# A change to a kernel

A Trainium2 kernel in raw Bass. Each change is traced through the code before it is run; then its result is given, and at the end why.

## The inputs

The reference program's inputs, by name, type and shape:

~~~text
x: float32 [625, 1024]
src: int32 [10625]
dst: int32 [10625]
edge_type_8: int32 [10625]
edge_weight: float32 [10625]
L0_gnn_W: float32 [1024, 1024]
L0_mix_Wq: float32 [1024, 1024]
L0_mix_Wk: float32 [1024, 1024]
L0_mix_Wv: float32 [1024, 1024]
L0_mix_proj: float32 [1024, 256]
L0_ffn_router_w: float32 [1024, 16]
L0_ffn_router_b: float32 [16]
L0_ffn_w_gate: float32 [16, 1024, 1408]
L0_ffn_w_up: float32 [16, 1024, 1408]
L0_ffn_w_down: float32 [16, 1408, 1024]
L0_ffn_sw_gate: float32 [1024, 1408]
L0_ffn_sw_up: float32 [1024, 1408]
L0_ffn_sw_down: float32 [1408, 1024]
L1_gnn_weight: float32 [8, 1024, 1024]
L1_gnn_root: float32 [1024, 1024]
L1_gnn_bias: float32 [1024]
L1_gnn_w_gate: float32 [2048, 1024]
L1_gnn_b_gate: float32 [1024]
L1_mix_Wqkv: float32 [1024, 3072]
L1_mix_bqkv: float32 [3072]
L1_mix_Wout: float32 [1024, 1024]
L1_mix_bout: float32 [1024]
L1_mix_omega: float32 [64, 256]
L1_ffn_w_router: float32 [1024, 8]
L1_ffn_w1: float32 [8, 1024, 64]
L1_ffn_w3: float32 [8, 1024, 64]
L1_ffn_w2: float32 [8, 64, 1024]
L1_ffn_ws1: float32 [1024, 64]
L1_ffn_ws3: float32 [1024, 64]
L1_ffn_ws2: float32 [64, 1024]
~~~

## The kernel

This version passes the check below. Parts that the changes do not touch are left out, as marked.

~~~python
import concourse.bass as bass
from concourse import mybir
ALU = mybir.AluOpType
ACT = mybir.ActivationFunctionType
F32 = mybir.dt.float32
F32R = mybir.dt.float32r
BF16 = mybir.dt.bfloat16
I32 = mybir.dt.int32
U32 = mybir.dt.uint32
U16 = mybir.dt.uint16
AX = mybir.AxisListType.X
N, D, T, TP = 625, 1024, 5, 125
NT, H = 628, 314
KD = D // 128
EC = 85
NCH, NBK = 123, 40
# ... lines 17 to 24 left out
        self.name, self.sem, self.step, self.n, self.at = name, nc.alloc_semaphore(name), step, 0, {}
    def up(self, *keys):
        self.n += self.step
        for k in keys:
            self.at[k] = self.n
        return self.sem, self.step
class Quiet:
# ... lines 32 to 36 left out
    def snap(self, *a, **k):
        return 0
# ... lines 39 to 41 left out
    def wait_ge(self, sig, *key):
        v = sig.n if not key else sig.at.get(key[0], 0) if self.counting else sig.at[key[0]]
        if v > self.had.get(sig.name, 0):
            self.e.wait_ge(sig.sem, v)
            self.had[sig.name] = v
class Banks:
    def __init__(self, nc):
        self.ps = nc.alloc_psum_tensor("ps", [128, 8, 512], F32)
        self.emptied = [Sig(nc, f"bank{b}_emptied") for b in range(8)]
        self.begin()
    def begin(self):
        self.next, self.held, self.group, self.need, self.outs = 0, set(), {}, {}, {}
# ... lines 54 to 56 left out
        for key, got in self.group.items():
# ... lines 58 to 62 left out
    def take(self, key, n=1, wide=1):
        got, at = [], self.next
        for i in range(8):
            b = (self.next + i) % 8
            if len(got) == n:
                break
            if b in self.held or (wide == 2 and (b % 2 or b + 1 in self.held)):
                continue
            got.append(b)
            at = (b + wide) % 8
        assert len(got) == n, key
        self.next = at
        self.need[key] = [[self.last[b + j] for j in range(wide) if self.last[b + j]] for b in got]
        for i, b in enumerate(got):
            for j in range(wide):
                self.last[b + j] = (self.emptied[b], ("all", key, i))
        self.group[key] = got
        return got
    def before(self, key, i=None):
        return self.need[key][i] if i is not None else [x for y in self.need[key] for x in y]
    def out(self, key, i=0, tag=None):
        self.outs.setdefault((key, i), []).append(tag)
        return self.emptied[self.group[key][i]].sem, 1
    def done(self, key, i=0, tag=None):
        return self.emptied[self.group[key][i]], (key, i, tag)
    def empty(self, key, i=0):
        return self.emptied[self.group[key][i]], ("all", key, i)
    def one(self, b, rows=128, a=0, n=512):
        return self.ps[0:rows, b, a:a + n]
    def two(self, b, rows=slice(0, 128)):
        return self.ps[rows, b:b + 2, 0:H]
    def halves(self, b, rows=128):
        return [self.one(b, rows, 0, H), self.one(b + 1, rows, 0, H)]
class Chunk:
    def __init__(self, key, src, n, region, keep=None, pool=False):
        self.key, self.src, self.n, self.region, self.keep, self.pool = key, src, n, region, keep, pool
class Weights:
    def __init__(self, m):
        self.m, self.all, self.of = m, [], {}
    def add(self, key, src, n, region, **how):
        self.of[key] = len(self.all)
        self.all.append(Chunk(key, src, n, region, **how))
    def place(self, raws, rings):
        for r in range(3):
            mine = [c for c in self.all if c.region == r]
            was, held, slot = {}, {}, 0
# ... lines 109 to 129 left out
        self.nc, self.base, self.size = nc, (nc.sbuf_base + 31) // 32 * 32, size
        nc.alloc_sbuf_tensor("slab", [128, size // 4], F32)
    def at(self, name, off, n, dt=F32):
        assert off % 32 == 0 and off + n * (2 if dt in (BF16, U16) else 4) <= self.size, (name, off, n)
        return self.nc.alloc_sbuf_tensor_at(name, [128, n], dt, offset=self.base + off)[:, :]
def mm(e, out, l, r, start, stop):
    return e.matmul(out, l, r, start=start, stop=stop, skip_group_check=True)
# ... lines 137 to 142 left out
def tt(e, out, x, y, op):
    return e.tensor_tensor(out, x, y, op)
def ts(e, out, x, s1, s2, op0, op1=None):
    return e.tensor_scalar(out, x, s1, s2, op0) if op1 is None else e.tensor_scalar(out, x, s1, s2, op0, op1)
def stt(e, out, x, s, y, op0, op1):
    return e.scalar_tensor_tensor(out=out, in0=x, scalar=s, in1=y, op0=op0, op1=op1)
def lo_of(e, lo, src, hi):
    return e.tensor_tensor(lo, src, hi.bitcast(F32), ALU.subtract)
def rows(ap, k):
    return ap.rearrange("p (t d) -> p t d", t=k)
def two(ap):
    return ap.rearrange("p (i n) -> p i n", i=2)
def W2(a, lo, hi, half):
    return a[lo * 128:hi * 128, half * 512:(half + 1) * 512].rearrange("(k p) c -> p k c", p=128)
class Program:
    def __init__(self, nc, a, out):
        self.nc, self.a, self.out = nc, a, out
        self.memory(nc)
        m = self.m
# ... lines 162 to 168 stand in the diff
        self.sigs = {}
        self.units = []
        for f0 in range(0, FB, 2):
            fbs = list(range(f0, min(f0 + 2, FB)))
# ... lines 173 to 175 left out
        self.x = m["x"][0:TP, :]
# ... lines 177 to 183 stand in the diff
        self.oR1 = o; o += 2 * 5120 * 4
        self.oR2 = o; o += 2 * 5024 * 4 + 64
        self.oR3 = o; o += 40352
        self.oX = o; o += 5120 * 4
# ... lines 188 to 191 left out
        def at(name, off, n, dt=F32):
            m[name] = M.at(name, off, n, dt)
# ... lines 194 to 196 left out
        R1, R2, R3, U, W = self.oR1, self.oR2, self.oR3, self.oU, self.oW
# ... lines 198 to 222 left out
        for i in range(2):
            at(f"od{i}", U + 12576 + i * 2528, NT, F32R)
            for j, n in enumerate(("lc", "lh", "ll")):
                at(f"{n}{i}", (U + 17632 if i == 0 else R3 + 12544) + j * 512, 128, F32R)
        at("soh", R2, NBK * EC, BF16)
        at("ssc", R2 + 6816, NBK * EC, BF16)
# ... lines 229 to 244 stand in the diff
        at("xin", R1, 1024)
        pair("xe0", R3, KD * C0)
        pair("xe1", R3 + 6272, KD * C0)
        pair("heT", R3 + 12544, FB * C0)
# ... lines 249 to 290 left out
        def small(name, n, dt=F32):
            at(name, o[0], n, dt)
            o[0] += (n * (2 if dt == BF16 else 4) + 31) // 32 * 32
# ... lines 294 to 299 left out
        small("zrow", 128)
        small("ones", 128, F32R)
# ... lines 302 to 317 stand in the diff
        small("dat", EC * 4)
        small("bkr", NCH + 1)
        at("ei", R2 + 27776, 3 * EC, I32)
        for n in ("kvf0", "kvf1"):
            at(n, S1, 256)
            S1 += 1024
# ... lines 324 to 330 stand in the diff
        small("r1", T)
        small("r2", T)
        small("nrm", T)
# ... lines 334 to 346 left out
    def s(self, name):
        if name not in self.sigs:
            self.sigs[name] = Sig(self.nc, name)
        return self.sigs[name]
    def landed(self, name):
        name = "landed_" + name
        if name not in self.sigs:
            self.sigs[name] = Sig(self.nc, name, 16)
        return self.sigs[name]
    def weights(self):
        a, m = self.a, self.m
        W = self.W = Weights(m)
# ... lines 359 to 495 left out
    def gpsimd(self, e):
        q = Line(e, self.counting)
# ... lines 498 to 508 stand in the diff
        e.dma_start(m["w"][0:TP, :], a["edge_weight"].rearrange("(p c) -> p c", p=TP)).then_inc(*self.landed("edge_weight").up(0))
        e.dma_start(m["bcol"], a["bcol"]).then_inc(*self.landed("bcol").up(0))
        e.dma_start(m["tri"], a["tri"]).then_inc(*self.landed("tri").up(0))
# ... lines 512 to 517 stand in the diff
                q.wait_ge(self.s("x_plus_xn"), T - 1)
                q.wait_ge(self.landed("placed"), 2 * T - 1)
            elif c.region:
                key = self.last0 if c.region == 1 else self.last1
                q.wait_ge(self.s("product"), key)
                q.wait_ge(*self.low(key))
            dst = c.at.rearrange("p (k c) -> p k c", k=c.src.shape[1]) if len(c.src.shape) == 3 else c.at
            e.dma_start(dst, c.src).then_inc(*self.landed(c.raw).up(c.key))
# ... lines 526 to 534 left out
    def a_high(self, q, key):
        for c in self.W.due(key, self.split):
            q.wait_ge(self.landed(c.raw), c.key)
            self.a_place(q, c)
            q.e.activation(c.hi, c.at, ACT.Copy).then_inc(*self.s("high").up(c.key))
            self.split += 1
# ... lines 541 to 550 left out
    def v_low(self, q, key):
        for c in self.W.due(key, self.split):
            if not c.pool:
                q.wait_ge(self.s("high"), c.key)
                lo_of(q.e, c.lo, c.at, c.hi).then_inc(*self.s("low").up(c.key))
            self.split += 1
# ... lines 557 to 566 left out
    def t_pair(self, q, key):
        b, = self.ps.take(key, 1, 2)
# ... lines 569 to 584 stand in the diff
            for j in range(min(2, nk - 2 * i)):
                k = 2 * i + j
                if ready:
                    q.wait_ge(*ready(k))
                for t in range(T):
                    if k == 0:
                        for emptied in self.ps.before(group, t):
                            q.wait_ge(*emptied)
                    c = slice(j * 512, (j + 1) * 512)
# ... lines 594 to 608 stand in the diff
        self.xd = self.ps.done(group, T - 1)
    def v_stats(self, q, L, t, c):
        o = self.m["st"][0:TP, t * 12 + c * 6:t * 12 + c * 6 + 6]
        i = self.m["x"][0:TP, t * D + c * 512:t * D + (c + 1) * 512]
        q.e.bn_stats(o, i).then_inc(*self.s("stats").up((L, t, c)))
        self.stats_at = (L, t, c)
    def t_features(self, q):
        e, m, ps = q.e, self.m, self.ps
        for n in ("Wk", "Wq"):
            bs = ps.take(n, 4)
# ... lines 619 to 621 left out
            for o in range(KD):
# ... lines 623 to 630 left out
                for k in range(KD):
                    R = [(m["proj_h"][:, k * 256:(k + 1) * 256], m["proj_l"][:, k * 256:(k + 1) * 256])]
# ... lines 633 to 636 left out
        e, m, ps = q.e, self.m, self.ps
        tot = m["ssc"][0:TP, EC - 1:NBK * EC:EC]
        b, = ps.take("counts", 1)
        for emptied in ps.before("counts"):
# ... lines 641 to 662 left out
        e, m, S = q.e, self.m, self.s("sorted")
# ... lines 664 to 764 left out
        self.xd = self.s("stats"), self.stats_at
    def p_sort(self, q):
# ... lines 767 to 781 left out
        for c in range(EC):
            to = bass.IndirectOffsetOnAxis(ap=m["idx"][0:TP, c:c + 1].bitcast(U32), axis=0)
# ... lines 784 to 797 left out
        e, ps = q.e, self.ps
        buf, _ = self.layernorm_of(L)
# ... lines 800 to 809 left out
        e, m, ps = q.e, self.m, self.ps
# ... lines 811 to 825 left out
        e, m, ps = q.e, self.m, self.ps
        buf, keep = self.layernorm_of(L)
        S = self.s("deviation")
# ... lines 829 to 881 left out
        m, ps = self.m, self.ps
# ... lines 883 to 894 left out
        e, m, ps = q.e, self.m, self.ps
        S = self.s("mix0_sums")
# ... lines 897 to 924 left out
        bs = ps.take("kv", 4)
        for emptied in ps.before("kv"):
# ... lines 927 to 936 left out
        for emptied in ps.before("zs"):
# ... lines 938 to 957 left out
        e, m, ps = q.e, self.m, self.ps
        for (group, h, _, x0, x1, hi, _) in self.elu_pieces():
# ... lines 960 to 978 left out
        keys = [(*p[0], p[1]) for p in self.elu_pieces()]
# ... lines 980 to 982 left out
        e, m, ps = q.e, self.m, self.ps
        for (group, h, src, x0, x1, hi, lo) in self.elu_pieces():
# ... lines 985 to 1021 left out
        self.xd = ps.done(("num", 1), T - 1)
    def t_adjacency(self, q):
        e, m, ps = q.e, self.m, self.ps
# ... lines 1025 to 1037 left out
        e, m, ps = q.e, self.m, self.ps
# ... lines 1039 to 1050 left out
        e, m, ps, regs = q.e, self.m, self.ps, self.regs
# ... lines 1052 to 1135 left out
        e, m, ps = q.e, self.m, self.ps
# ... lines 1137 to 1180 left out
        e, m, ps, S = q.e, self.m, self.ps, self.s("routed")
# ... lines 1182 to 1191 left out
            ins = ts(e, lt, src, m["bcol"][:, 32:33], None, ALU.add) if R == 0 else e.tensor_copy(lt, src)
# ... lines 1193 to 1234 left out
        e, m, S = q.e, self.m, self.s("routed")
# ... lines 1236 to 1247 left out
        e, m, ps, S = q.e, self.m, self.ps, self.s("routed")
# ... lines 1249 to 1300 left out
        e, m, ps = q.e, self.m, self.ps
# ... lines 1302 to 1318 left out
        e, m, ps = q.e, self.m, self.ps
# ... lines 1320 to 1342 left out
        e, m, ps = q.e, self.m, self.ps
# ... lines 1344 to 1372 left out
        ps, xin = self.ps, self.m["xin"]
        bs = ps.take(("enter", x), 2)
        for emptied in ps.before(("enter", x)):
# ... lines 1376 to 1381 left out
        ps = self.ps
        bs = ps.take((n, x), 3)
        for emptied in ps.before((n, x)):
# ... lines 1385 to 1394 left out
        ps = self.ps
        bs = ps.take(("turn", x), 3)
        for emptied in ps.before(("turn", x)):
# ... lines 1398 to 1403 left out
    def t_down(self, q, x):
        ps = self.ps
        bs = ps.take(("down", x), 2)
        for emptied in ps.before(("down", x)):
# ... lines 1408 to 1410 left out
        for f in range(FB):
            hi, lo = self.t_chunk(q, ("wd", x, f))
            L = tuple(self.m["heT_" + j][:, f * C0:(f + 1) * C0] for j in "hl")
# ... lines 1414 to 1417 left out
        e, m, ps = q.e, self.m, self.ps
# ... lines 1419 to 1463 left out
    def a_entered(self, q, x, j):
        hi, _, src = self.entered(x, j)
# ... lines 1466 to 1471 left out
    def v_entered(self, q, x, j):
        hi, lo, src = self.entered(x, j)
# ... lines 1474 to 1479 left out
    def a_turned(self, q, x, j):
        hi, _, src = self.turned(x, j)
# ... lines 1482 to 1485 left out
    def v_turned(self, q, x, j):
        hi, lo, src = self.turned(x, j)
# ... lines 1488 to 1500 left out
        e, m, ps = q.e, self.m, self.ps
# ... lines 1502 to 1545 left out
        m, ps = self.m, self.ps
# ... lines 1547 to 1562 left out
    def p_experts(self, q):
# ... lines 1564 to 1566 left out
        for i in range(2 * T):
            q.wait_ge(self.s("normalized"), (1, i // 2))
            to = bass.IndirectOffsetOnAxis(ap=m["sdi"][0:TP, i:i + 1].bitcast(U32), axis=0)
# ... lines 1570 to 1577 left out
        q.wait_ge(self.s("product"), ("wd", E0 - 1, FB - 1))
# ... lines 1579 to 1581 left out
        for i in range(2 * T):
            if i > 6:
                q.wait_ge(self.s("combined"), i - 7)
            of = bass.IndirectOffsetOnAxis(ap=m["sgi"][0:TP, i:i + 1].bitcast(U32), axis=0)
# ... lines 1586 to 1632 stand in the diff
        q.wait_ge(S)
        tt(e, slot, slot, same[:, 1:NCH + 1], ALU.mult).then_inc(*S.up())
# ... lines 1635 to 1665 stand in the diff
        q.wait_ge(*self.T_ready(2))
        self.t_trn(q, ("qkv", 8))
        self.t_trn(q, ("qkv", 0))
# ... lines 1669 to 1682 stand in the diff
            q.wait_ge(*ps.done(("qkv", 16 + p)))
            vf = m["oT"][:, 7 * NT:8 * NT]
# ... lines 1685 to 1709 stand in the diff
        bs = ps.take(key, 3)
        for emptied in ps.before(key):
# ... lines 1712 to 1717 left out
    def t_queries(self, q, p, s):
        m, ps = self.m, self.ps
        key = ("q", p, s)
        bs = ps.take(key, 2, 2)
        for emptied in ps.before(key):
            q.wait_ge(*emptied)
        q.wait_ge(self.s("z_low"), ("zq", p))
        for c2 in range(2):
            R = [tuple(m["zq_" + j][:, s * NT + i * H:s * NT + (i + 1) * H] for j in "hl") for i in range(2)]
            ins = mm3(q.e, ps.halves(bs[c2]), self.om(s, c2 * 128, (c2 + 1) * 128), R, True, True)
        ins.then_inc(*self.s("attention_sums").up(key))
    def t_values(self, q, p, s):
        m, ps = self.m, self.ps
        key = ("kv", p, s)
        b, = ps.take(key, 1)
        for emptied in ps.before(key):
# ... lines 1734 to 1737 left out
        for t in range(T):
            L = tuple(m["va_" + j][0:TP, t * 256 + s * 128:t * 256 + (s + 1) * 128] for j in "hl")
            R = [tuple(m[f"kp{s}_{j}"][0:TP, t * 256:(t + 1) * 256] for j in "hl")]
# ... lines 1741 to 1743 left out
        ps = self.ps
        key = ("kw", p, s)
        b, = ps.take(key, 1)
        for emptied in ps.before(key):
# ... lines 1748 to 1752 left out
    def t_attend(self, q, p, s):
        m, ps = self.m, self.ps
        key = ("out", p, s)
        outs = self.t_pair(q, key)
        q.wait_ge(*ps.done(("kw", p, s), 0, "low"))
        q.wait_ge(self.s("feature_low"), ("q", p, s))
        for c2 in range(2):
            L = tuple(m[f"kw{s}_{j}"][:, c2 * 128:(c2 + 1) * 128] for j in "hl")
            R = [tuple(m[f"qp{s}_{j}"][:, c2 * NT + i * H:c2 * NT + (i + 1) * H] for j in "hl") for i in range(2)]
# ... lines 1762 to 1764 left out
        ps = self.ps
# ... lines 1766 to 1773 left out
    def a_feature(self, q, kind, p, s):
        e, m, ps = q.e, self.m, self.ps
        dst, cut, et = self.feature_of(kind, p, s)
# ... lines 1777 to 1782 left out
        for i, (c, src) in enumerate(self.pieces(kind, p, s)):
            shape = two if kind == "q" else (lambda z: z)
            e.activation(shape(cut(et, c)), src, ACT.Exp).then_inc(*self.s("feature").up((kind, p, s, i)))
            e.activation(shape(cut(m[dst + "_h"], c)), src, ACT.Exp).then_inc(*ps.out((kind, p, s), i))
    def v_feature(self, q, kind, p, s):
        m, ps = self.m, self.ps
        dst, cut, et = self.feature_of(kind, p, s)
# ... lines 1790 to 1794 left out
    def a_z(self, q, nm, p):
        e, m, ps = q.e, self.m, self.ps
        col = (8 if nm == "zk" else 0) + p
        bias = m["bcol"][:, col:col + 1]
        zf = m["et0" if nm == "zk" else "et1"][:, 0:2 * NT].rearrange("p (s i n) -> p s i n", s=2, i=2)
        A, B = slice(0, 64), slice(64, 128)
# ... lines 1801 to 1812 left out
        e, m, ps = q.e, self.m, self.ps
# ... lines 1814 to 1822 left out
    def a_attention(self, q):
        e, m, ps = q.e, self.m, self.ps
# ... lines 1825 to 1833 left out
        self.a_high(q, ("qkv", 8))
        self.a_z(q, "zk", 0)
        self.a_high(q, ("qkv", 0))
        self.a_z(q, "zq", 0)
# ... lines 1838 to 1847 stand in the diff
            if p:
                q.wait_ge(self.s("turned_values"), p - 1)
# ... lines 1850 to 1858 stand in the diff
                if p:
                    q.wait_ge(self.s("attention_sums"), ("kv", p - 1, 1))
# ... lines 1861 to 1895 stand in the diff
        return hi, lo, self.ps.one(self.ps.group["v", p][i], TP, 0, (tb - ta) * 128).rearrange("p (t z c) -> p t z c", t=tb - ta, z=2)
    def a_part(self, q, k):
        q.wait_ge(self.s("attended"), 6 if k < 4 else 7)
        q.wait_ge(self.s("attention_sums"), ("q", 7, 1) if k < 4 else ("out", 7, 1))
        q.e.activation(self.m[f"oh{k}"], self.m["oT"][:, k * NT:(k + 1) * NT], ACT.Copy).then_inc(*self.s("out_high").up(k))
    def v_part(self, q, k):
        q.wait_ge(self.s("out_high"), k)
        lo_of(q.e, self.m[f"ol{k}"], self.m["oT"][:, k * NT:(k + 1) * NT], self.m[f"oh{k}"]).then_inc(*self.s("out_low").up(k))
# ... lines 1904 to 1929 left out
        m, ps = self.m, self.ps
# ... lines 1931 to 1938 left out
    def v_attention(self, q):
        e, m, ps = q.e, self.m, self.ps
# ... lines 1941 to 1943 left out
        self.v_low(q, ("qkv", 8))
        self.v_z(q, "zk", 0)
        self.v_low(q, ("qkv", 0))
        self.v_z(q, "zq", 0)
# ... lines 1948 to 1995 stand in the diff
# ... lines 1996 to 1999 left out
    def t_rel(self, q, r, o):
        key = ("rel", r, o)
        outs = self.t_pair(q, key)
# ... lines 2003 to 2011 left out
    def t_count_in(self, q, r):
        m = self.m
        outs = self.t_pair(q, ("in", r))
# ... lines 2015 to 2020 left out
    def t_sums(self, q, r):
        e, m = q.e, self.m
        q.wait_ge(self.landed("norm_by_nodes"), 1)
        for k in range(KD):
            outs = self.t_pair(q, (("agg", r), k))
# ... lines 2026 to 2033 left out
    def a_relations(self, q):
        e, m, ps = q.e, self.m, self.ps
        ua = m["ua"]
        for i, (n, b) in enumerate((("nh", "nat_h"), ("nl", "nat_l"))):
            q.wait_ge(self.s("attention_sums"), ("out", 7, 1))
# ... lines 2039 to 2048 stand in the diff
# ... lines 2049 to 2055 left out
            for o in range(KD):
                self.a_high(q, ("rel", r, o))
# ... lines 2058 to 2063 stand in the diff
        if r:
            q.wait_ge(*ps.done((("agg", r - 1), KD - 1)))
        else:
            q.wait_ge(self.s("product"), ("Wout", 1, 3))
        ts(q.e, two(m["icnt"]), ps.two(ps.group["in", r][0]), 2.0, None, ALU.max).then_inc(*ps.out(("in", r)))
        q.wait_ge(*ps.done(("in", r)))
        q.e.reciprocal(m["icnt"], m["icnt"]).then_inc(*self.s("over_count").up(r))
    def v_mean(self, q, r, k):
        m, ps = self.m, self.ps
        q.wait_ge(self.s("aggregated"), (("agg", r), k))
        q.wait_ge(self.s("over_count"), r)
        if r or k > 1:
            was = (r, k - 2) if k > 1 else (r - 1, KD - 2 + k)
# ... lines 2077 to 2083 stand in the diff
        c = slice(k * NT, (k + 1) * NT)
        q.wait_ge(self.s("mean_high"), (r, k))
        lo_of(q.e, m["T_l"][:, c], m[f"ta{k % 2}"], m["T_h"][:, c]).then_inc(*self.s("mean_low").up((r, k)))
# ... lines 2087 to 2103 stand in the diff
                if k < KD:
# ... lines 2105 to 2107 left out
            for o in range(KD):
# ... lines 2109 to 2111 left out
                q.wait_ge(self.s("product"), key)
                q.wait_ge(*ps.done(("rel", r - 1, o) if r else ("root", o)))
                tt(e, uo, ps.two(ps.group[key][0]), uo, ALU.add).then_inc(*ps.out(key))
                if r == 7:
                    c = slice(o * NT, (o + 1) * NT)
                    q.wait_ge(self.s("u_high"), o)
                    lo_of(e, m["uT_l"][:, c], ua[:, c], m["uT_h"][:, c]).then_inc(*self.s("u_low").up(o))
# ... lines 2119 to 2124 stand in the diff
            if r:
                q.wait_ge(self.s("counts"), r - 1)
            steps = rows(m["steps"][0:TP, :], T)
            e.dma_start(steps, self.d_adj[r * N:(r + 1) * N, :].rearrange("(s p) n -> p s n", p=TP)).then_inc(*self.landed("steps").up(r))
# ... lines 2129 to 2131 left out
            e.tensor_tensor(rows(self.counts(r)[0:TP, :], T)[:, :, 0:NT - 1], steps[:, :, 1:NT], steps[:, :, 0:NT - 1], ALU.subtract).then_inc(*self.s("counts").up(r))
    def t_gate(self, q):
        e, m, ps = q.e, self.m, self.ps
        for o in range(KD):
            outs = self.t_pair(q, ("z", o))
# ... lines 2137 to 2150 left out
    def t_back(self, q, o):
        ps = self.ps
        bs = ps.take(("back", o), 2)
        for emptied in ps.before(("back", o)):
# ... lines 2155 to 2160 left out
        e, m, ps = q.e, self.m, self.ps
# ... lines 2162 to 2173 left out
    def v_gate(self, q):
        e, m, ps = q.e, self.m, self.ps
        t0, t1, t2 = (m[n] for n in ("t0", "t1", "t2"))
        G = self.s("gate")
        for o in range(KD):
# ... lines 2179 to 2184 left out
            else:
                q.wait_ge(self.s("product"), ("rel", 7, KD - 1))
            tt(e, t2, m["TG_h"][:, c].bitcast(F32), m["TG_l"][:, c].bitcast(F32), ALU.add).then_inc(*G.up())
            q.wait_ge(G)
            q.wait_ge(self.s("tanh"), o)
            tt(e, t1, t1, t2, ALU.subtract).then_inc(*G.up())
            q.wait_ge(G)
            q.wait_ge(*ps.done(("z", o)))
            tt(e, t1, t1, t0, ALU.mult).then_inc(*G.up())
# ... lines 2194 to 2200 stand in the diff
    def v_back(self, q, o):
        ps = self.ps
        bs = ps.group["back", o]
        xv = rows(self.x, T)[:, :, o * 128:(o + 1) * 128]
        q.wait_ge(self.s("back"), o)
        q.wait_ge(*self.xd)
        tt(q.e, xv[:, 0:4, :], ps.one(bs[0], TP).rearrange("p (t c) -> p t c", t=4), xv[:, 0:4, :], ALU.add).then_inc(*ps.out(("back", o), 0))
        tt(q.e, xv[:, 4, :], ps.one(bs[1], TP, 0, 128), xv[:, 4, :], ALU.add).then_inc(*ps.out(("back", o), 1))
        self.xd = ps.done(("back", o), 1)
# ... lines 2210 to 2230 left out
    def t_weigh(self, q, j):
        m = self.m
        outs = self.t_pair(q, ("cwj", j))
# ... lines 2234 to 2241 left out
        e, m, ps = q.e, self.m, self.ps
# ... lines 2243 to 2266 left out
        e, m, ps = q.e, self.m, self.ps
# ... lines 2268 to 2299 left out
        e, m, S = q.e, self.m, self.s("routed")
# ... lines 2301 to 2310 left out
def _arrays(i):
# ... lines 2312 to 2322 left out
    sel = np.zeros((128, NF1 * 128), np.float32)
    for c in range(9 * 64):
        sel[c // 64, c] = 1.0
# ... lines 2326 to 2337 stand in the diff
    w3 = np.concatenate([f["L1_ffn_w3"].transpose(1, 0, 2).reshape(D, 512), f["L1_ffn_ws3"]], axis=1)
# ... lines 2339 to 2345 stand in the diff
        "swd": f["L0_ffn_sw_down"], "wg": f["L0_ffn_w_gate"], "wu": f["L0_ffn_w_up"], "wd": f["L0_ffn_w_down"],
        "rel": np.stack([cb(w) for w in f["L1_gnn_weight"]]), "root": cb(f["L1_gnn_root"]),
        "gate": cb(f["L1_gnn_w_gate"]).reshape(8, 128, 2, 1024).transpose(0, 2, 1, 3),
# ... lines 2349 to 2367 left out
~~~

## The check

Each version is built for the chip and then run in the instruction-level simulator with its race detector on. The run must end, and the outputs must be finite and agree with the reference within bounds. A version can fail by a data race, a semaphore race, a deadlock, NaN or inf, wrong values, a read of memory that it has not written, or a refusal by the build. The simulator fills memory that was never written with NaN and refuses most reads of bytes that still belong to an earlier tile. The race detector takes semaphore waits and drains, with what follows from them, as order. Queue order serves between TensorE's matmuls and transposes, except in the row-tile case below; on another engine it does not order a compute instruction's write after an earlier compute instruction's read, whatever the distance. It also counts as data races, when nothing orders them, two engines on one PSUM bank and 32-partition quadrant, reads included; two matmuls from different row tiles of one tiling mode into one bank and quadrant; and two Pool instructions in which different Q7 cores both read or both write the same 16 partitions, the cores being counted from each operand's start partition. A wait on an engine's compute instruction covers its earlier compute instructions. Most reads of SBUF or PSUM bytes last written under another tensor's name are refused, padding included.

## Change 1, to the kernel above

~~~diff
--- before.py
+++ after.py
@@ -162,7 +162,6 @@
         self.d = {n: nc.dram_tensor("scr_" + n, (128, 5120), F32).ap() for n in ("nh", "nl", "th", "tl")}
         self.d_edges = nc.dram_tensor("scr_edges", (128 * NCH, 4), F32).ap()
         self.d_adj = nc.dram_tensor("scr_adj", ((NBK + 1 + NCH) * TP, NT), F32).ap()
-        self.d_x = nc.dram_tensor("scr_x", (TP, T * D), F32).ap()
         self.ei = nc.dram_tensor("scr_ei", (E0 * C0 + 2 * N, D), F32).ap()
         self.eo = nc.dram_tensor("scr_eo", (E0 * C0, D), F32).ap()
         self.ps = Banks(nc)
@@ -177,7 +176,7 @@
         self.ident, self.iota = m["cst"][:, 0:128], m["cst"][:, 128:128 + NT]
         self.weights()
         self.regs = [nc.alloc_register(mybir.EngineType.DVE, f"adj{i}") for i in range(8)]
-        self.slots = [nc.alloc_register(mybir.EngineType.Pool, f"slot{i}") for i in range(8)]
+        self.slots = [nc.alloc_register(mybir.EngineType.SP, f"slot{i}") for i in range(4)]
     def memory(self, nc):
         M = Memory(nc, SLAB)
         o = 0
@@ -229,16 +228,12 @@
         at("smk", R2 + 13632, NBK * EC, BF16)
         at("st1", R2 + 13632, NBK * EC)
         at("dg", R2 + 13632, NCH + 1, F32R)
-        X = self.oX
         for i in range(4):
-            at(f"bod{i}", X + i * 1280, NT, BF16)
-            at(f"blc{i}", X + 5120 + i * 256, 128, BF16)
-            at(f"acc{i}", X + 6144 + i * 2528, NT)
-        at("seb", X + 16256, NCH * 4)
-        at("bias", X + 18240, NCH)
-        at("same", X + 18752, NCH + 1)
-        at("bslot", X + 19264, NCH)
-        at("brows", X + 19776, NCH, I32)
+            at(f"acc{i}", R3 + 20224 + i * 2528, NT)
+        for i in range(6):
+            at(f"bod{i}", R3 + 30336 + i * 1280, NT, BF16)
+        for i in range(8):
+            at(f"blc{i}", R3 + 38016 + i * 256, 128, BF16)
         at("steps", R3, T * NT)
         at("icnt", R3 + 12576, NT)
         at("xn", R1, 5120)
@@ -302,16 +297,19 @@
         small("trib", 128, BF16)
         small("oneb", 128, BF16)
         spair("om", 512)
-        self.brow_at = o[0]
-        small("brow", 1280)
-        B = self.brow_at
+        B = o[0]
+        small("et1", 1280)
+        at("seb", B, NCH * 4)
+        at("bias", B + 1984, NCH)
+        at("same", B + 2496, NCH + 1)
+        at("bslot", B + 3008, NCH)
+        at("brows", B + 3520, NCH, I32)
         at("ta0", B, NT)
         at("ta1", B + 2528, NT)
         at("se", B, NCH * 4)
         pair("sw", B + 1984, NCH)
         at("off", B + 3008, 2 * NCH, I32)
         at("idx", B + 4000, EC, I32)
-        at("et1", B, 1280)
         S1 = o[0]
         for n in ("srcf", "dstf", "typf", "w", "bk", "blk"):
             small(n, EC)
@@ -324,7 +322,7 @@
         at("kw1_h", S0, 256, F32R)
         at("kw1_l", S1, 256, F32R)
         assert S1 + 1024 <= o[0]
-        small("bcol", 6 * 8)
+        small("bcol", 7 * 8)
         small("st", T * 12)
         small("mv", T * 2)
         small("r0", T)
@@ -498,11 +496,12 @@
         self.p_sort(q)
         self.p_adjacency(q)
         self.p_experts(q)
-        self.p_attention(q)
+        self.p_tallies(q)
         self.p_relations(q)
     def sync(self, e):
         q = Line(e, self.counting)
         a, m = self.a, self.m
+        blocks = list(self.blocks())
         for i, n in enumerate(("src", "dst", "edge_type_8")):
             e.dma_start(m["ei"][0:TP, i * EC:(i + 1) * EC], a[n].rearrange("(p c) -> p c", p=TP)).then_inc(*self.landed(n).up(0))
         e.dma_start(m["cst"], a["cst"]).then_inc(*self.landed("cst").up(0))
@@ -512,6 +511,11 @@
         for c in self.W.all:
             if c.key == ("Wq", 0):
                 e.dma_start(rows(self.x, T), a["x"].rearrange("(t p) d -> p t d", p=TP)).then_inc(*self.landed("x").up(0))
+            n = self.W.of[c.key] - self.W.of["Wout", 0, 0] - 4
+            if 0 <= n < 16:
+                self.s_store_tallies(q, [*blocks[n - 1][2][3:], *blocks[n][2][:3]] if n else blocks[n][2][:3])
+            elif n == 16:
+                self.s_store_tallies(q, blocks[15][2][3:])
             if c.raw_over:
                 q.wait_ge(*self.low(c.raw_over.key))
             elif c.region == 1 and c.raw in ("er0", "er1"):
@@ -569,16 +573,28 @@
         for emptied in self.ps.before(key):
             q.wait_ge(*emptied)
         return self.ps.halves(b)
-    def t_trn(self, q, key, name="T"):
+    def t_trn(self, q, key, name="T", slot=None):
         outs = self.t_pair(q, key)
+        if slot is not None:
+            b = self.ps.group[key][0]
+            self.ps.held = {b, b + 1}
         hi, lo = self.t_chunk(q, key)
         for k in range(KD):
             c = slice(k * 128, (k + 1) * 128)
             ins = mm3(q.e, outs, (hi[:, c], lo[:, c]), self.Tk(k, name), k == 0, k == KD - 1)
-        ins.then_inc(*self.s("product").up(key))
-    def t_nat(self, q, name, h, nk, lhs, ready=None, more=()):
+            if k == KD - 1:
+                ins.then_inc(*self.s("product").up(key))
+            if slot is not None:
+                self.t_tally(q, slot + k)
+        self.ps.held = set()
+    def t_nat(self, q, name, h, nk, lhs, ready=None, more=(), slot=None):
         group = (name, *more, h)
+        if slot:
+            was = self.ps.group[(name, *more, 0)]
+            self.ps.held, self.ps.next = set(range(8)) - set(was), was[0]
         bs = self.ps.take(group, T)
+        if slot is not None:
+            self.ps.held = set(bs)
         for i in range((nk + 1) // 2):
             key = (name, *more, h, i)
             hi, lo = self.t_chunk(q, key)
@@ -594,15 +610,19 @@
                     ins = mm3(q.e, [self.ps.one(bs[t], TP)], lhs(k, t), [(hi[:, c], lo[:, c])], k == 0, k == nk - 1)
                     if k == nk - 1:
                         ins.then_inc(*self.s("product").up((*group, "t", t), key))
-            if k < nk - 1:
-                ins.then_inc(*self.s("product").up(key))
+                    elif t == T - 1 and j == min(2, nk - 2 * i) - 1:
+                        ins.then_inc(*self.s("product").up(key))
+                    if slot is not None:
+                        self.t_tally(q, slot + k * T + t)
+        self.ps.held = set()
+    def v_add_x1(self, q, group, h, t):
+        c = slice(t * D + h * 512, t * D + (h + 1) * 512)
+        q.wait_ge(self.s("product"), (*group, "t", t))
+        q.wait_ge(*self.xd)
+        tt(q.e, self.x[:, c], self.ps.one(self.ps.group[group][t], TP), self.x[:, c], ALU.add).then_inc(*self.ps.out(group, t))
     def v_add_x(self, q, group, h, stats=None):
-        e = q.e
         for t in range(T):
-            c = slice(t * D + h * 512, t * D + (h + 1) * 512)
-            q.wait_ge(self.s("product"), (*group, "t", t))
-            q.wait_ge(*self.xd)
-            tt(e, self.x[:, c], self.ps.one(self.ps.group[group][t], TP), self.x[:, c], ALU.add).then_inc(*self.ps.out(group, t))
+            self.v_add_x1(q, group, h, t)
             if stats is not None:
                 q.wait_ge(*self.ps.done(group, t))
                 self.v_stats(q, stats, t, h)
@@ -1586,47 +1606,63 @@
             e.indirect_dma_start(m[f"yg{i % 7}"][0:TP, :], None, self.eo[:, :], of).then_inc(*self.landed(f"gathered{i % 7}").up(i))
     def om(self, s, a, b):
         return tuple(self.m["om_" + j][:, s * 256 + a:s * 256 + b] for j in "hl")
-    def tally(self, p, i):
-        n = 2 * (9 * p + i - 4)
-        return range(max(n, 0), min(n + 2, NCH))
-    def t_tally(self, q, p, i):
+    def blocks(self):
+        keys = [("Wout", h, i) for h in range(2) for i in range(4)] + [("root", o) for o in range(KD)]
+        n = 0
+        for b, key in enumerate(keys):
+            size = 10 if b < 8 else 8
+            yield b, key, [c for c in range(n - 21, n + size - 21) if 0 <= c < NCH]
+            n += size
+    def tally_halves(self, c):
+        ps = self.ps
+        if c + 21 < 80:
+            return [(i, slice(i * H, (i + 1) * H), ps.one(ps.group["tally", c][i], TP, 0, H)) for i in range(2)]
+        return [(0, slice(0, NT), ps.two(ps.group["tally", c][0], slice(0, TP)))]
+    def t_tally(self, q, slot):
+        m, ps = self.m, self.ps
+        c = slot - 21
+        if not 0 <= c < NCH:
+            return
+        if slot < 80:
+            bs = ps.take(("tally", c), 2)
+        else:
+            b, = ps.take(("tally", c), 1, 2)
+            bs = [b, b + 1]
+        for emptied in ps.before(("tally", c)):
+            q.wait_ge(*emptied)
+        q.wait_ge(self.s("chunk_sources"), c)
+        q.wait_ge(self.s("chunk_signs"), c)
+        for h in range(2):
+            ins = mm(q.e, ps.one(bs[h], TP, 0, H), m[f"blc{c % 8}"][:, 0:TP], m[f"bod{c % 6}"][:, h * H:(h + 1) * H], True, True)
+        ins.then_inc(*self.s("tallied").up(c))
+    def a_signs(self, q, chunks):
         m = self.m
-        for c in self.tally(p, i):
-            outs = self.t_pair(q, ("tally", c))
-            q.wait_ge(self.s("chunk_sources"), c)
-            q.wait_ge(self.s("chunk_signs"), c)
-            for h in range(2):
-                ins = mm(q.e, outs[h][0:TP], m[f"blc{c % 4}"][:, 0:TP], m[f"bod{c % 4}"][:, h * H:(h + 1) * H], True, True)
-            ins.then_inc(*self.s("tallied").up(c))
-    def a_tally(self, q, p, i):
-        m = self.m
-        for c in self.tally(p, i + 1):
+        for c in chunks:
             q.wait_ge(self.s("chunk_bias"), 0)
-            if c > 3:
-                q.wait_ge(self.s("tallied"), c - 4)
-            q.e.activation(m[f"bod{c % 4}"], self.iota, ACT.Sign, bias=m["bias"][:, c:c + 1]).then_inc(*self.s("chunk_signs").up(c))
-    def v_tally(self, q, p, i):
+            if c > 5:
+                q.wait_ge(self.s("tallied"), c - 6)
+            q.e.activation(m[f"bod{c % 6}"], self.iota, ACT.Sign, bias=m["bias"][:, c:c + 1]).then_inc(*self.s("chunk_signs").up(c))
+    def v_tally(self, q, c):
         m, ps = self.m, self.ps
-        if (p, i) == (0, 2):
-            self.v_slots(q)
-        for c in self.tally(p, i):
-            acc, was = m[f"acc{c % 4}"][0:TP, :], m[f"acc{(c - 1) % 4}"][0:TP, :]
-            q.wait_ge(self.s("tallied"), c)
-            if c > 3:
-                q.wait_ge(self.landed(f"tally{c % 4}"), c - 4)
-            src = ps.two(ps.group["tally", c][0], slice(0, TP))
+        acc, was = m[f"acc{c % 4}"][0:TP, :], m[f"acc{(c - 1) % 4}"][0:TP, :]
+        q.wait_ge(self.s("tallied"), c)
+        if c > 3:
+            q.wait_ge(self.landed(f"tally{c % 4}"), c - 4)
+        for i, cut, src in self.tally_halves(c):
+            shape = two if len(src.shape) == 3 else (lambda z: z)
             if c:
-                q.wait_ge(*ps.done(("tally", c - 1)))
-                ins = stt(q.e, two(acc), two(was), m["same"][0:TP, c:c + 1], src, ALU.mult, ALU.add)
+                for j, _, _ in self.tally_halves(c - 1):
+                    q.wait_ge(*ps.done(("tally", c - 1), j))
+                ins = stt(q.e, shape(acc[:, cut]), shape(was[:, cut]), m["same"][0:TP, c:c + 1], src, ALU.mult, ALU.add)
             else:
-                q.wait_ge(self.landed("x_kept"), 0)
-                ins = q.e.tensor_copy(two(acc), src)
-            ins.then_inc(*ps.out(("tally", c)))
+                q.wait_ge(self.s("attended"), 7)
+                ins = q.e.tensor_copy(acc[:, cut], src)
+            ins.then_inc(*ps.out(("tally", c), i))
     def v_slots(self, q):
         e, m, S = q.e, self.m, self.s("slots")
         bkr, nxt = m["bkr"][0:TP, 0:NCH], m["bkr"][0:TP, 1:NCH + 1]
         same, slot = m["same"][0:TP, :], m["bslot"][0:TP, :]
-        q.wait_ge(self.landed("x_kept"), 0)
+        q.wait_ge(self.s("feature_low"), ("q", 7, 1))
         e.memset(same[:, 0:1], 0.0).then_inc(*S.up())
         tt(e, same[:, 1:NCH + 1], bkr, nxt, ALU.is_equal).then_inc(*S.up())
         stt(e, slot, self.iota[0:TP, 0:NCH], float(NBK + 1), bkr, ALU.add, ALU.subtract).then_inc(*S.up())
@@ -1635,31 +1671,30 @@
         q.wait_ge(S)
         tt(e, slot, slot, bkr, ALU.add).then_inc(*S.up())
         q.wait_ge(S)
-        ts(e, m["brows"][0:TP, :], slot, float(TP), m["bcol"][0:TP, 33:34], ALU.mult, ALU.add).then_inc(*S.up("rows"))
+        ts(e, m["brows"][0:TP, :], slot, float(TP), None, ALU.mult).then_inc(*S.up("rows"))
         q.wait_ge(self.landed("chunks_again"), 0)
         ts(e, m["bias"], m["seb"].rearrange("p (c f) -> p c f", f=4)[:, :, 1], -1.0, -0.5, ALU.mult, ALU.add).then_inc(*self.s("chunk_bias").up(0))
-    def p_attention(self, q):
+    def p_tallies(self, q):
         e, m = q.e, self.m
         seb = m["seb"].rearrange("p (c f) -> p c f", f=4)
-        q.wait_ge(self.s("normalized"), (2, T - 1))
-        e.dma_start(self.d_x, self.x).then_inc(*self.landed("x_kept").up(0))
-        q.wait_ge(self.landed("x_kept"), 0)
+        q.wait_ge(self.s("feature_low"), ("q", 7, 1))
         e.dma_start(m["seb"], self.d_edges.rearrange("(p c) f -> p (c f)", p=128)).then_inc(*self.landed("chunks_again").up(0))
         q.wait_ge(self.landed("chunks_again"), 0)
-        for c in range(NCH + 2):
-            if c < NCH:
-                if c > 3:
-                    q.wait_ge(self.s("tallied"), c - 4)
-                e.tensor_scalar(m[f"blc{c % 4}"], self.iota[:, 0:128], seb[:, c, 0:1], None, ALU.is_equal).then_inc(*self.s("chunk_sources").up(c))
-            if c > 1:
-                c -= 2
-                q.wait_ge(*self.ps.done(("tally", c)))
-                q.wait_ge(self.s("slots"), "rows")
-                to = bass.IndirectOffsetOnAxis(ap=m["brows"][0:TP, c:c + 1].bitcast(U32), axis=0)
-                e.indirect_dma_start(self.d_adj, to, m[f"acc{c % 4}"][0:TP, :], None).then_inc(*self.landed(f"tally{c % 4}").up(c))
-        for i in range(4):
-            q.wait_ge(self.landed(f"tally{i}"), NCH - 1 - (NCH - 1 - i) % 4)
-        e.dma_start(self.x, self.d_x).then_inc(*self.landed("x_back").up(0))
+        for c in range(NCH):
+            if c > 7:
+                q.wait_ge(self.s("tallied"), c - 8)
+            else:
+                q.wait_ge(self.s("attended"), 7)
+            e.tensor_scalar(m[f"blc{c % 8}"], self.iota[:, 0:128], seb[:, c, 0:1], None, ALU.is_equal).then_inc(*self.s("chunk_sources").up(c))
+    def s_store_tallies(self, q, chunks):
+        e, m = q.e, self.m
+        for c in chunks:
+            q.wait_ge(self.s("slots"), "rows")
+            e.reg_load(self.slots[c % 4], m["brows"][0:1, c:c + 1])
+            v = e.snap(self.slots[c % 4], min_val=0, max_val=(NBK + NCH) * TP)
+            for i, _, _ in self.tally_halves(c):
+                q.wait_ge(*self.ps.done(("tally", c), i))
+            e.dma_start(self.d_adj[bass.ds(v, TP), :], m[f"acc{c % 4}"][0:TP, :]).then_inc(*self.landed(f"tally{c % 4}").up(c))
     def t_attention(self, q):
         e, m, ps = q.e, self.m, self.ps
         q.wait_ge(*self.low(("om", 0)))
@@ -1669,14 +1704,10 @@
         for p in range(8):
             self.t_keys(q, p, 0)
             self.t_queries(q, p, 0)
-            self.t_tally(q, p, 0)
             if p:
                 self.t_attend(q, p - 1, 1)
-            self.t_tally(q, p, 1)
             self.t_trn(q, ("qkv", 16 + p))
-            self.t_tally(q, p, 2)
             self.t_keys(q, p, 1)
-            self.t_tally(q, p, 3)
             bs = ps.take(("v", p), 2)
             for emptied in ps.before(("v", p)):
                 q.wait_ge(*emptied)
@@ -1685,25 +1716,20 @@
             for t in range(T):
                 ins = e.transpose(ps.one(bs[t // 4], TP, (t % 4) * 128, 128), vf[:, t * TP:(t + 1) * TP], self.ident)
             ins.then_inc(*self.s("turned_values").up(p))
-            self.t_tally(q, p, 4)
             if p < 7:
                 self.t_trn(q, ("qkv", 9 + p))
-            self.t_tally(q, p, 5)
             self.t_queries(q, p, 1)
-            self.t_tally(q, p, 6)
             self.t_values(q, p, 0)
             if p < 7:
                 self.t_trn(q, ("qkv", 1 + p))
-            self.t_tally(q, p, 7)
             self.t_turn_values(q, p, 0)
             self.t_values(q, p, 1)
-            self.t_tally(q, p, 8)
             self.t_attend(q, p, 0)
             self.t_turn_values(q, p, 1)
         self.t_attend(q, 7, 1)
         oh = lambda k, t: tuple(m[f"o{j}{k}"][:, t * TP:(t + 1) * TP] for j in "hl")
-        self.t_nat(q, "Wout", 0, KD, oh, lambda k: (self.s("out_low"), k))
-        self.t_nat(q, "Wout", 1, KD, oh)
+        self.t_nat(q, "Wout", 0, KD, oh, lambda k: (self.s("out_low"), k), slot=0)
+        self.t_nat(q, "Wout", 1, KD, oh, slot=40)
     def t_keys(self, q, p, s):
         m, ps = self.m, self.ps
         key = ("k", p, s)
@@ -1838,10 +1864,8 @@
         for p in range(8):
             self.a_feature(q, "k", p, 0)
             self.a_feature(q, "q", p, 0)
-            self.a_tally(q, p, 0)
             if p:
                 self.a_out(q, p - 1, 1)
-            self.a_tally(q, p, 1)
             self.a_high(q, ("qkv", 16 + p))
             vf = m["oT"][:, 7 * NT:8 * NT]
             q.wait_ge(self.s("product"), ("qkv", 16 + p))
@@ -1850,9 +1874,7 @@
             else:
                 q.wait_ge(self.landed("kept_norm"), 3)
             e.activation(two(vf), ps.two(ps.group["qkv", 16 + p][0]), ACT.Identity, bias=m["bcol"][:, 40 + p:41 + p]).then_inc(*ps.out(("qkv", 16 + p)))
-            self.a_tally(q, p, 2)
             self.a_feature(q, "k", p, 1)
-            self.a_tally(q, p, 3)
             for i in range(2):
                 hi, _, src = self.va(p, i)
                 q.wait_ge(self.s("turned_values"), p)
@@ -1861,35 +1883,25 @@
                 else:
                     q.wait_ge(self.s("halves_of_va"), 1)
                 e.activation(hi, src, ACT.Copy).then_inc(*ps.out(("v", p), i, "high"))
-            self.a_tally(q, p, 4)
             if p < 7:
                 self.a_high(q, ("qkv", 9 + p))
                 self.a_z(q, "zk", p + 1)
-            self.a_tally(q, p, 5)
             self.a_feature(q, "q", p, 1)
-            self.a_tally(q, p, 6)
             if p == 7:
                 for k in range(4):
                     self.a_part(q, k)
             self.a_kvf(q, p, 0)
             if p < 7:
                 self.a_high(q, ("qkv", 1 + p))
-            self.a_tally(q, p, 7)
             self.a_kw(q, p, 0)
             if p < 7:
                 self.a_z(q, "zq", p + 1)
             self.a_kvf(q, p, 1)
-            self.a_tally(q, p, 8)
             self.a_out(q, p, 0)
             self.a_kw(q, p, 1)
         self.a_out(q, 7, 1)
         for k in range(4, 8):
             self.a_part(q, k)
-        q.wait_ge(self.s("feature_low"), ("q", 7, 1))
-        e.dma_start(m["brow"][0:TP, 0:D], self.a["bout"].partition_broadcast(TP)).then_inc(*self.landed("brow").up(0))
-        for h in range(2):
-            for i in range(4):
-                self.a_high(q, ("Wout", h, i))
     def va(self, p, i):
         ta, tb = ((0, 4), (4, 5))[i]
         hi, lo = (self.m["va_" + j][0:TP, :].rearrange("p (t z c) -> p t z c", t=T, z=4)[:, ta:tb, 0:4:3, :] for j in "hl")
@@ -1948,48 +1960,35 @@
         for p in range(8):
             self.v_feature(q, "k", p, 0)
             self.v_feature(q, "q", p, 0)
-            self.v_tally(q, p, 0)
             if p:
                 self.v_tail(q, p - 1)
-            self.v_tally(q, p, 1)
             self.v_low(q, ("qkv", 16 + p))
-            self.v_tally(q, p, 2)
             self.v_feature(q, "k", p, 1)
-            self.v_tally(q, p, 3)
             for i in range(2):
                 hi, lo, src = self.va(p, i)
                 q.wait_ge(*ps.done(("v", p), i, "high"))
                 lo_of(e, lo, src, hi).then_inc(*ps.out(("v", p), i, "low"))
-            self.v_tally(q, p, 4)
             if p < 7:
                 self.v_low(q, ("qkv", 9 + p))
                 self.v_z(q, "zk", p + 1)
-            self.v_tally(q, p, 5)
             self.v_feature(q, "q", p, 1)
-            self.v_tally(q, p, 6)
             if p == 7:
                 for k in range(4):
                     self.v_part(q, k)
             if p < 7:
                 self.v_low(q, ("qkv", 1 + p))
-            self.v_tally(q, p, 7)
             self.v_kw(q, p, 0)
             if p < 7:
                 self.v_z(q, "zq", p + 1)
-            self.v_tally(q, p, 8)
             self.v_out(q, p, 0)
             self.v_kw(q, p, 1)
         self.v_tail(q, 7)
         for k in range(4, 8):
             self.v_part(q, k)
-        self.xd = self.landed("x_back"), 0
-        for h in range(2):
-            for i in range(4):
-                self.v_low(q, ("Wout", h, i))
-            self.v_add_x(q, ("Wout", h), h)
+        self.v_slots(q)
     def t_relations(self, q):
         for o in range(KD):
-            self.t_trn(q, ("root", o))
+            self.t_trn(q, ("root", o), slot=80 + 8 * o)
         self.t_count_in(q, 0)
         for r in range(8):
             self.t_sums(q, r)
@@ -2039,10 +2038,14 @@
             q.wait_ge(self.s("out_low"), 7)
             q.wait_ge(self.landed("kept_norm"), 3)
             e.dma_start(m[b][0:TP, :].bitcast(F32), self.d[n][0:TP, :]).then_inc(*self.landed("norm_by_nodes").up(i))
-        for o in range(KD):
-            self.a_high(q, ("root", o))
-            q.wait_ge(self.s("product"), ("root", o))
-            e.activation(two(ua[:, o * NT:(o + 1) * NT]), ps.two(ps.group["root", o][0]), ACT.Identity, bias=m["bcol"][:, 16 + o:17 + o]).then_inc(*ps.out(("root", o)))
+        blocks = list(self.blocks())
+        for b, key, _ in blocks:
+            self.a_high(q, key)
+            ahead = blocks[b + 1][2] if b < 15 else []
+            self.a_signs(q, ahead[:6])
+            if b > 7:
+                self.a_root(q, b - 8)
+            self.a_signs(q, ahead[6:])
         for r in range(8):
             for k in range(KD):
                 q.wait_ge(*ps.done((("agg", r), k)))
@@ -2058,6 +2061,11 @@
                 if r == 7:
                     q.wait_ge(*ps.done(("rel", 7, o)))
                     e.activation(m["uT_h"][:, o * NT:(o + 1) * NT], ua[:, o * NT:(o + 1) * NT], ACT.Copy).then_inc(*self.s("u_high").up(o))
+    def a_root(self, q, o):
+        m, ps = self.m, self.ps
+        q.wait_ge(self.s("product"), ("root", o))
+        q.wait_ge(self.s("product"), ("Wout", 1, 3))
+        q.e.activation(two(m["ua"][:, o * NT:(o + 1) * NT]), ps.two(ps.group["root", o][0]), ACT.Identity, bias=m["bcol"][:, 16 + o:17 + o]).then_inc(*ps.out(("root", o)))
     def v_over(self, q, r):
         m, ps = self.m, self.ps
         q.wait_ge(self.s("counted_in"), r)
@@ -2077,7 +2085,8 @@
             q.wait_ge(self.s("mean_high"), was)
             q.wait_ge(self.s("mean_low"), was)
         else:
-            q.wait_ge(self.s("x_plus_bias"), T - 1)
+            for i in range(4):
+                q.wait_ge(self.landed(f"tally{i}"), NCH - 1 - (NCH - 1 - i) % 4)
         tt(q.e, two(m[f"ta{k % 2}"]), ps.two(ps.group[("agg", r), k][0]), two(m["icnt"]), ALU.mult).then_inc(*ps.out((("agg", r), k)))
     def v_mean_low(self, q, r, k):
         m = self.m
@@ -2087,17 +2096,21 @@
     def v_relations(self, q):
         e, m, ps = q.e, self.m, self.ps
         ua = m["ua"]
-        q.wait_ge(self.landed("brow"), 0)
-        for t in range(T):
-            c = slice(t * D, (t + 1) * D)
-            q.wait_ge(*self.xd)
-            tt(e, self.x[:, c], self.x[:, c], m["brow"][0:TP, 0:D], ALU.add).then_inc(*self.s("x_plus_bias").up(t))
-        self.xd = self.s("x_plus_bias"), T - 1
-        for o in range(KD):
-            self.v_low(q, ("root", o))
-            if o == 2:
+        for b, key, chunks in self.blocks():
+            if b == 9:
                 q.wait_ge(self.s("attention_sums"), ("out", 7, 1))
                 e.memset(m["ones"].bitcast(F32), 1.0).then_inc(*self.s("ones_again").up(0))
+            if b == 8:
+                for t in range(T):
+                    self.v_add_x1(q, ("Wout", 1), 1, t)
+            for i in range(max(len(chunks), 5)):
+                if b == 4 and i < T:
+                    self.v_add_x1(q, ("Wout", 0), 0, i)
+                if i < len(chunks):
+                    self.v_tally(q, chunks[i])
+                if i == 4:
+                    self.v_low(q, key)
+        self.xd = ps.done(("Wout", 1), T - 1)
         for r in range(8):
             self.v_over(q, r)
             for k in range(KD + 1):
@@ -2119,6 +2132,8 @@
     def p_relations(self, q):
         e, m = q.e, self.m
         q.wait_ge(self.s("product"), ("Wout", 1, 3))
+        for i in range(4):
+            q.wait_ge(self.landed(f"tally{i}"), NCH - 1 - (NCH - 1 - i) % 4)
         for r in range(2):
             e.memset(self.counts(r)[0:TP, NT - 1:T * NT:NT].bitcast(I32), 0).then_inc(*self.s("counts").up())
         for r in range(8):
@@ -2194,7 +2209,7 @@
             q.wait_ge(G)
             if o > 1:
                 q.wait_ge(self.s("back"), o - 2)
-            tt(e, m[f"t3{o % 2}"], t1, t2, ALU.add).then_inc(*self.s("gated").up(o))
+            stt(e, m[f"t3{o % 2}"], t1, m["bcol"][:, 48 + o:49 + o], t2, ALU.add, ALU.add).then_inc(*self.s("gated").up(o))
             if o:
                 self.v_back(q, o - 1)
         self.v_back(q, KD - 1)
@@ -2326,12 +2341,13 @@
     half = np.full((64, 256), -0.5, np.float32)
     om = f["L1_mix_omega"]
     om2 = np.concatenate([np.concatenate([om, half], axis=0), np.concatenate([half, om], axis=0)], axis=1)
-    bc = np.zeros((128, 48), np.float32)
+    bc = np.zeros((128, 56), np.float32)
     bqkv = f["L1_mix_bqkv"]
     bc[:, 0:16] = bqkv[0:2048].reshape(16, 128).T
     bc[:, 16:24] = f["L1_gnn_bias"].reshape(8, 128).T
     bc[:, 24:32] = f["L1_gnn_b_gate"].reshape(8, 128).T
     bc[:, 40:48] = bqkv[2048:].reshape(8, 128).T
+    bc[:, 48:56] = f["L1_mix_bout"].reshape(8, 128).T
     bc[:, 33] = np.arange(128)
     bc[0:16, 32] = f["L0_ffn_router_b"]
     w1 = np.concatenate([f["L1_ffn_w1"].transpose(1, 0, 2).reshape(D, 512), f["L1_ffn_ws1"]], axis=1)
@@ -2339,7 +2355,7 @@
     w2 = np.concatenate([f["L1_ffn_w2"].reshape(512, D), f["L1_ffn_ws2"], np.zeros((64, D), np.float32)], axis=0)
     r = {
         "x": f["x"], "cst": cst, "tri": tri, "src": f["src"], "dst": f["dst"], "edge_type_8": f["edge_type_8"],
-        "edge_weight": f["edge_weight"], "bcol": bc, "bout": f["L1_mix_bout"], "om": om2,
+        "edge_weight": f["edge_weight"], "bcol": bc, "om": om2,
         "proj": f["L0_mix_proj"].reshape(2, 4, 128, 256).transpose(0, 2, 1, 3).reshape(2, 128, 1024),
         "Wk": cb(f["L0_mix_Wk"]), "Wq": cb(f["L0_mix_Wq"]), "WvT": f["L0_mix_Wv"].T, "W0": f["L0_gnn_W"],
         "rw": cb(padc(f["L0_ffn_router_w"], 128))[0], "swg": cb(f["L0_ffn_sw_gate"]), "swu": cb(f["L0_ffn_sw_up"]),
~~~

### Trace

1. Hunks in order.
- `d_x` removed; `slots` become 4 SP registers.
- `acc0..3`, six `bod`, eight `blc` move from the x area to R3+20224 and up.
- `seb`, `bias`, `same`, `bslot`, `brows` now lie over `et1`; `brow` goes; `bcol` is 56 wide.
- `sync` stores tallies between weight loads.
- `t_trn` and `t_nat` take `slot`, hold banks and call `t_tally`; `v_add_x1` is split out.
- Tally code is rewritten per chunk; `p_tallies` replaces `p_attention`.
- The attention loops on TensorE, ScalarE and VectorE lose their tallies; `Wout` high/low work moves into the relations functions.
- `v_mean` and `p_relations` wait for all stores.
- The bias `bout` moves into the gate's `stt` through `bcol` 48..55.

2. Space and names. `acc` spans R3+20224 to 20224+4·2528=30336; `bod` to 30336+6·1280=38016; `blc` to 38016+8·256=40064, under 40352. All offsets divide by 32. In the 5120-byte `et1`: `seb` 0..1968, `bias` 1984..2476, `same` 2496..2992, `bslot` 3008..3500, `brows` 3520..4012, disjoint. `bcol` grows 32 bytes; the slab limit is left out.

3. Chunk count. `blocks` has 8·10+8·8=144 slots and c=slot−21, so the last slot 143 gives c=122=NCH−1. Block 2 has chunks 0..8, block 4 has 19..28, block 8 has 59..66, block 15 has 115..122. `t_nat` produces `slot + k*T + t` up to 79, and `t_trn` with `slot=80+8*o` up to 143. Every list agrees.

4. Banks. With `slot=0`, five banks are held and each tally takes two of the other three. With `slot=40`, `held` is everything but `was` and `next=was[0]`, so the same five return in cyclic order: t meets its own earlier t. Each `before(group, t)` waits for `v_add_x1(("Wout",0),0,t)`. VectorE in block 4 runs add 0, tally 19, add 1, tally 20; TensorE runs t=0, tally 19, t=1. No circle there. From slot 80, `take(...,1,2)` uses the three pairs outside the held one. Root 0 with pair A and eight tallies B,C,D,B,C,D,B,C makes root 1 use D and its first tally A, which needs `a_root(0)`. ScalarE reaches that after `ahead[:6]`, whose waits are tallies of block 8 only. Closed by that order.

5. Does ScalarE wait in a circle? At step b it runs `a_high(key)`, signs `ahead[:6]` (tallied c−6, block b), then `ahead[6:]`, needing the first tallies of block b+1. TensorE can run those only with high and low of block b+1. ScalarE's own `a_high` for b+1 comes later, and VectorE runs `v_low(q, key)` after five tallies of block b. So each relies on `W.due` reaching at least one chunk past `key`. Its body is left out. Its `for c in ... due(key, self.split)` form, with a running `split`, fits a look-ahead but does not prove it. This stays a possible deadlock.

6. With one chunk of look-ahead, block 2: VectorE block 1 gives low(2); ScalarE step 1 gives high(2) and signs 0..5; TensorE tallies 0..2 release signs 6..8. VectorE does tallies 0..4, then low(3), which needs ScalarE's `a_high` at step 2, past signs 8, needing tallied 2. TensorE's tally 6 needs VectorE's tally 5, and that is after low(3). Nothing returns on itself.

7. SP. At n it stores `blocks[n-1][3:]` and `blocks[n][:3]`, then loads the weight of n+4. VectorE's fifth tally of a block waits for `landed` of that block's first, stored before that load. The eighth waits for index 3, stored only at n+1, after the load's `raw_over` wait on some `low`; `v_low` at i==4 comes before the eighth. Ring depths are left out, but the 3 and the 5 fit together. n==16 stores the rest of block 15.

8. SP stores. `reg_load` waits for `slots` "rows", the VectorE write of `brows`. The slot is bucket or 41+c, at most 163, times 5=815=`max_val`; rows 815..819 lie inside 164·5=820. Dropping column 33 is right, since a base row replaces per-partition rows. Both halves' `ps.done` precede the store. Each `landed` semaphore has one store in flight because VectorE waits c−4 before rewriting `acc`. That meets the Trainium skill's DMA warning against two transfers sharing a semaphore.

9. `acc` on VectorE: tally c reads `acc[(c-1)%4]` after waiting both halves of c−1. Tally c+4 rewrites bytes read by tally c+1; its wait on done(c+3) covers that read. At c=59 the halves change from two to one; `tally_halves(58)` still waits two. The `stt` has one PSUM input, within the Trainium skill's limit for VectorE.

10. `bod` is rewritten after tallied c−6 and `blc` after c−8, matching six and eight buffers. `blc` and `acc` first wait on `attended` 7, and `bod` on `chunk_bias`, which follows `v_slots` after the last `v_part`. What previously lived at R3+20224 is left out. However, 8·2528=20224 exactly, so the new start looks chosen to clear eight row-sized pieces below.

11. Reuse of `et1`: `seb` and `same` are written after `feature_low` ("q",7,1), which marks the last read of `et1`. Later `ta0` and `ta1` overwrite `seb`, `bias` and `brows`. For r=0, k=0 and 1, `v_mean` waits all four last `landed` values; a landed store implies its SP register load, its tally, and thereby the Pool and ScalarE reads. Pool's `counts` memset waits for the same four and `Wout` (1,3). Closed.

12. x. It stays in place, so `x_back` is no longer needed; `xd` remains the earlier x write until block 8 ends and becomes `done(("Wout",1), T-1)`. The moved bias: `t3` is [128 features, nodes], and `bc[:, 48:56]=bout.reshape(8,128).T` gives feature o·128+p at column 48+o. `v_back` adds `t3` turned back into x once per o, so bout enters once. The printed GNN path uses the normalized copy, not x, in between. Values agree.

13. `t_nat` product: the `elif` at t==T−1 and the last j equals the former increment after the loop. `held` is cleared at each end, so later `take` calls are free.

14. Counting pass: `tally_halves` in `sync` needs `ps.group` filled by TensorE's trace. The order of passes is left out; Pool already called `ps.done` for tallies, which gives no word on SP.

15. Weighing. No certain fault appears. The riskiest new access is the SP store of `acc` at a register row with `ta0`/`ta1` later over `brows`, closed by `q.wait_ge(self.landed(f"tally{i}"), ...)` in `v_mean`. The leading residual risk is a deadlock if `due` does not look ahead, then a buffer overlap in unseen lines. A pass is forecast.

Verdict before the run: it passes the check (chance of passing: 69 in 100).

### Result

The version passed the check.

## Why change 1 passed

A near version deadlocked:

~~~text
DeadlockException: Deadlock detected!
simulate(): machine quiescent with 29 timeline(s) still parked — deadlock:
  core 0 I-11787: parked on SemWait { wait: SyncWait { sync_type: semaphore, id: 104, ant_name: Some("bank4_emptied"), wait_mode: sem_ge_imm, wait_value: Some(165), wait_reg: None }, receive_overhead_ns: 12 }
  core 0 I-22005: parked on SemWait { wait: SyncWait { sync_type: semaphore, id: 139, ant_name: Some("tallied"), wait_mode: sem_ge_imm, wait_value: Some(63), wait_reg: None }, receive_overhead_ns: 8 }
[cut]
~~~

From that version to this one:

~~~diff
--- before.py
+++ after.py
@@ -576,4 +576,7 @@
     def t_trn(self, q, key, name="T", slot=None):
         outs = self.t_pair(q, key)
+        if slot is not None:
+            b = self.ps.group[key][0]
+            self.ps.held = {b, b + 1}
         hi, lo = self.t_chunk(q, key)
         for k in range(KD):
@@ -584,4 +587,5 @@
             if slot is not None:
                 self.t_tally(q, slot + k)
+        self.ps.held = set()
     def t_nat(self, q, name, h, nk, lhs, ready=None, more=(), slot=None):
         group = (name, *more, h)
@@ -2037,10 +2041,10 @@
         blocks = list(self.blocks())
         for b, key, _ in blocks:
-            if b > 8:
-                self.a_root(q, b - 9)
             self.a_high(q, key)
-            if b < 15:
-                self.a_signs(q, blocks[b + 1][2])
-        self.a_root(q, 7)
+            ahead = blocks[b + 1][2] if b < 15 else []
+            self.a_signs(q, ahead[:6])
+            if b > 7:
+                self.a_root(q, b - 8)
+            self.a_signs(q, ahead[6:])
         for r in range(8):
             for k in range(KD):
~~~

The riskiest place is the interleaving in `t_trn`. `self.t_tally(q, slot + k)` runs inside an accumulation group that has not yet issued its `product`, and each tally from slot 80 takes a bank pair. Four pairs exist. `self.ps.held = {b, b + 1}` keeps the group's pair out of that rotation.

Without it, root 0 on pair A would be followed by tallies 59, 60, 61 on B, C, D, and tally 62 (slot 83, k = 3) would take A again. That tally waits for `a_root(0)`, which waits for root 0's `product`, issued only after k = 7 on the same TensorE queue. The near version's message fits: a wait on `bank4_emptied`, and `tallied` stuck below 63, the increment of chunk 62. That the first wait is this tally's is likely; the message gives its instruction only as `I-11787`.

With the hold, root 1 uses D and tally 67 uses A, so `a_root(0)` must come early. The old ScalarE order put it after the signs of 67 to 74. Sign 73 waits for tally 67, so that order with only the hold added would form another circle (not run). Now `self.a_signs(q, ahead[:6])` covers 67 to 72, waiting only up to tally 66, then `a_root(0)` runs. The rule comes from the code.

On a chip. No chip run of this version is shown, and a pass in the simulator leaves that open.

The trace in hindsight. The forecast was right. Step 4 decided it: it rotates the three pairs outside the held one and places `a_root(0)` after six signs that wait only for block 8.

Step 8 is false: "times 5=815" and "rows 815..819 lie inside 164·5=820". The factor is `TP` = 125, so the last base row is 163·125 = 20375, equal to `max_val`, and rows 20375 to 20499 lie inside 20500. The bound still holds. Step 12's "until block 8 ends" is also inexact: `self.xd = ps.done(("Wout", 1), T - 1)` stands after the loop over all 16 blocks, which changes nothing, since blocks 9 to 15 do not read `xd`.

Step 5's look-ahead of `W.due`, step 7's ring depths, step 10's former tenants and step 14's pass order rested on left-out lines. The pass settles that none of them stops or spoils this run.

To carry over. When other PSUM work is interleaved into an open accumulation group, check that the rotation cannot hand out the group's own bank before its last matmul, and then re-trace which later take first needs that bank emptied and where the emptying instruction sits in its queue.
